# A change to a kernel

A Trainium2 kernel in Tile. Each change is traced through the code before it is run; then its result is given, and at the end why.

## The inputs

From the reference program:

~~~python
kernel_name = 'mk_conv_attn_hybrid_d2_conv_nchw256_7828d5'
~~~

The reference program's inputs, by name, type and shape:

~~~text
x: float32 [8, 256, 32, 32]
L0_conv_w_qkv: float32 [256, 1536]
L0_conv_b_qkv: float32 [1536]
L0_conv_w_out: float32 [512, 256]
L0_conv_b_out: float32 [256]
L1_attn_W: float32 [256, 256]
L1_ffn_router_w: float32 [8, 256]
L1_ffn_w1: float32 [8, 256, 256]
L1_ffn_b1: float32 [8, 256]
L1_ffn_w2: float32 [8, 256, 256]
L1_ffn_b2: float32 [8, 256]
~~~

## The kernel

This version passes the check below.

~~~python
from contextlib import ExitStack
import concourse.bass as bass
import concourse.tile as tile
from concourse import mybir
from concourse.bass import ts
from concourse.masks import make_identity
from concourse._compat import with_exitstack
from concourse.ap import dram_disjoint_views
F32 = mybir.dt.float32
I32 = mybir.dt.int32
AF = mybir.ActivationFunctionType
ALU = mybir.AluOpType
AX = mybir.AxisListType
@with_exitstack
def kernel_body(
    ctx: ExitStack,
    tc: tile.TileContext,
    x: bass.AP,
    w_qkv: bass.AP,
    b_qkv: bass.AP,
    w_out: bass.AP,
    b_out: bass.AP,
    W: bass.AP,
    router_w: bass.AP,
    w1: bass.AP,
    b1: bass.AP,
    w2: bass.AP,
    b2: bass.AP,
    out: bass.AP,
):
    nc = tc.nc
    P = 128
    B, C, S = x.shape
    E, D, FF = w1.shape
    INNER = w_out.shape[0]
    DK = 64
    SCALE = DK ** (-0.5)
    NCC = C // P
    NT = S // P
    NH2 = S // 512
    NPAIR = INNER // P
    NFC = FF // P
    GROUPS = [list(range(B - 1)), [B - 1]]
    R = 2
    BR = R * P
    WROW = NCC * FF + NFC * D + NFC + D
    NWB = 3
    dram = ctx.enter_context(tc.tile_pool(name="dram", bufs=1, space=bass.MemoryType.DRAM))
    const = ctx.enter_context(tc.tile_pool(name="const", bufs=1))
    one = ctx.enter_context(tc.tile_pool(name="one", bufs=1))
    two = ctx.enter_context(tc.tile_pool(name="two", bufs=2))
    four = ctx.enter_context(tc.tile_pool(name="four", bufs=4))
    expp = ctx.enter_context(tc.tile_pool(name="expp", bufs=6))
    small = ctx.enter_context(tc.tile_pool(name="small", bufs=6))
    rowp = ctx.enter_context(tc.tile_pool(name="rowp", bufs=3))
    keep = ctx.enter_context(tc.tile_pool(name="keep", bufs=8))
    ps_big = ctx.enter_context(tc.tile_pool(name="ps_big", bufs=3, space=bass.MemoryType.PSUM))
    ps_acc = ctx.enter_context(tc.tile_pool(name="ps_acc", bufs=2, space=bass.MemoryType.PSUM))
    def big(name):
        return ps_big.tile([P, 1024], F32, tag="big", name=name)
    def acc(name):
        return ps_acc.tile([P, 512], F32, tag="acc", name=name)
    def load_x(b):
        xT = two.tile([P, NCC, S], F32, tag="xT", name=f"xT_{b}")
        nc.sync.dma_start(xT, x[b].rearrange("(cc p) s -> p cc s", p=P))
        return xT
    wqkv = const.tile([P, NCC, 3, INNER], F32, name="wqkv")
    w_raw = one.tile([P, NCC, 3 * INNER], F32, tag="res", name="w_raw")
    next_x = two.tile([P, NCC, S], F32, tag="xT", name="xT_0")
    for cc in range(NCC):
        nc.sync.dma_start(next_x[:, cc, :], x[0, ts(cc, P), :])
        nc.sync.dma_start(w_raw[:, cc, :], w_qkv[ts(cc, P), :])
    for t in (2, 0, 1):
        for cc in range(NCC):
            copy = nc.scalar.copy if cc == 0 else nc.vector.tensor_copy
            copy(
                wqkv[:, cc, t, :].rearrange("p (h d) -> p h d", d=DK),
                w_raw[:, cc, :].rearrange("p (h t d) -> p h t d", t=3, d=DK)[:, :, t, :],
            )
    b_src = b_qkv.rearrange("(h t d) -> t h d", t=3, d=DK)
    b_rows = two.tile([NPAIR, 2, P], F32, tag="xb", name="b_rows")
    for t in range(2):
        nc.sync.dma_start(
            b_rows[:, t, :].rearrange("g (h d) -> g h d", d=DK),
            b_src[t].rearrange("(g h) d -> g h d", h=2),
        )
    b_v = const.tile([P, INNER], F32, name="b_v")
    nc.sync.dma_start(
        b_v.rearrange("p (h d) -> p h d", d=DK), b_src[2].partition_broadcast(P)
    )
    wo = const.tile([P, NPAIR, C], F32, name="wo")
    nc.sync.dma_start(wo, w_out.rearrange("(g p) c -> p g c", p=P))
    b_o = const.tile([P, C], F32, name="b_o")
    nc.sync.dma_start(b_o, b_out.partition_broadcast(P))
    W_rows = two.tile([P, NCC, D], F32, tag="tr", name="W_rows")
    nc.gpsimd.dma_start(W_rows, W.rearrange("(ec p) d -> p ec d", p=P))
    r_rows = two.tile([E, D], F32, tag="hb", name="r_rows")
    nc.gpsimd.dma_start(r_rows, router_w)
    b1_rows = four.tile([E * NFC, P], F32, tag="vs", name="b1_rows")
    nc.gpsimd.dma_start(b1_rows, b1.rearrange("e (fc p) -> (e fc) p", p=P))
    ident = const.tile([P, P], F32, name="ident")
    make_identity(nc, ident)
    rank = const.tile([P, NT, E], F32, name="rank")
    for e in range(E):
        nc.gpsimd.memset(rank[:, :, e : e + 1], float(E - e))
    e_iota = const.tile([P, E], F32, name="e_iota")
    nc.gpsimd.iota(
        e_iota, [[1, E]], base=0, channel_multiplier=0, allow_small_or_imprecise_dtypes=True
    )
    NBMAX = max(2 * len(g) * S // BR + E - 1 for g in GROUPS)
    b_iota = const.tile([P, NBMAX], F32, name="b_iota")
    nc.gpsimd.iota(
        b_iota, [[1, NBMAX]], base=0, channel_multiplier=0, allow_small_or_imprecise_dtypes=True
    )
    p_iota = const.tile([P, 1], F32, name="p_iota")
    nc.gpsimd.iota(
        p_iota, [[1, 1]], base=0, channel_multiplier=1, allow_small_or_imprecise_dtypes=True
    )
    r_iota = const.tile([P, 1], F32, name="r_iota")
    nc.gpsimd.iota(
        r_iota, [[1, 1]], base=0, channel_multiplier=R, allow_small_or_imprecise_dtypes=True
    )
    ones = const.tile([P, P], F32, name="ones")
    nc.gpsimd.memset(ones, 1.0)
    before = const.tile([P, P], F32, name="before")
    nc.gpsimd.affine_select(
        before,
        ones,
        pattern=[[1, P]],
        base=0,
        channel_multiplier=-1,
        compare_op=ALU.is_gt,
        fill=0.0,
    )
    later = const.tile([P, E, NT], F32, name="later")
    nc.gpsimd.memset(later, 1.0)
    nc.gpsimd.memset(later[:, :, 0:1], 0.0)
    wpack = dram.tile([E * P, WROW], F32, name="wpack")
    wbs = [const.tile([P, WROW], F32, name=f"wb_{i}") for i in range(NWB)]
    ps = acc("ps_bqk")
    for t in range(2):
        nc.tensor.transpose(ps[:, ts(t, NPAIR)], b_rows[:, t, :], ident[:NPAIR, :NPAIR])
    b_qk = const.tile([P, 2, NPAIR], F32, name="b_qk")
    nc.vector.tensor_copy(b_qk.rearrange("p t g -> p (t g)"), ps[:, : 2 * NPAIR])
    ps = acc("ps_W")
    for ec in range(NCC):
        for dc in range(NCC):
            nc.tensor.transpose(
                ps[:, dc * D + ec * P : dc * D + (ec + 1) * P], W_rows[:, ec, ts(dc, P)], ident
            )
    WT = const.tile([P, NCC, D], F32, name="WT")
    nc.vector.tensor_copy(WT.rearrange("p dc e -> p (dc e)"), ps)
    ps = acc("ps_r")
    for dc in range(NCC):
        nc.tensor.transpose(ps[:, ts(dc, E)], r_rows[:, ts(dc, P)], ident[:E, :E])
    rT = const.tile([P, NCC, E], F32, name="rT")
    nc.vector.tensor_copy(rT.rearrange("p dc e -> p (dc e)"), ps[:, : NCC * E])
    ps = acc("ps_b1")
    nc.tensor.transpose(ps[:, : E * NFC], b1_rows, ident[: E * NFC, : E * NFC])
    b1T = const.tile([P, E * NFC], F32, name="b1T")
    nc.vector.tensor_copy(b1T, ps[:, : E * NFC])
    def bcast(t, n):
        return t.unsqueeze(2).to_broadcast([P, NT, n])
    def layer_norm(t, dst, eps, name):
        mv = small.tile([P, NT, 2], F32, tag="mv", name=f"mv_{name}")
        for i in range(NT):
            st = small.tile([P, nc.vector.BN_STATS_DIM], F32, tag="st", name=f"st_{name}_{i}")
            nc.vector.bn_stats(st, t[:, i, :])
            nc.vector.bn_aggr(mv[:, i, :], st)
        rstd = small.tile([P, NT], F32, tag="rstd", name=f"rstd_{name}")
        nc.vector.tensor_scalar_add(rstd, mv[:, :, 1], eps)
        nc.scalar.activation(rstd, rstd, AF.Sqrt)
        nc.vector.reciprocal(rstd, rstd)
        for i in range(NT):
            nc.vector.tensor_scalar(
                dst[:, i, :], t[:, i, :], mv[:, i, 0:1], rstd[:, i : i + 1], ALU.subtract, ALU.mult
            )
    def to_channels(t, dst, name):
        for cc in range(NCC):
            pt = big(f"pt_{name}_{cc}")
            for i in range(NT):
                nc.tensor.transpose(pt[:, ts(i, P)], t[:, i, ts(cc, P)], ident)
            nc.vector.tensor_copy(dst[:, cc, :], pt)
    def prepare():
        zero = wbs[0][:, : 2 * D]
        with tc.issue_after(evicted[0, 0, 1].ins):
            nc.vector.memset(zero, 0.0)
        def fill(group):
            per = E * group.cap // (2 * P)
            return [
                nc.sync.dma_start(
                    group.rows.rearrange("(p c r) d -> p c (r d)", p=P, r=2)[:, c : c + 32],
                    zero.unsqueeze(1).to_broadcast([P, 32, 2 * D]),
                )
                for c in range(0, per, 32)
            ]
        first = fill(groups[0])[0]
        with tc.issue_after(first.ins):
            pack()
            for group in groups[1:]:
                fill(group)
    def pack():
        wp = wpack.rearrange("(e p) c -> e p c", p=P)
        for dc in range(NCC):
            nc.sync.dma_start(
                wp[:, :, ts(dc, FF)], w1.rearrange("e (dc p) f -> dc e p f", p=P)[dc]
            )
        at = NCC * FF
        for fc in range(NFC):
            nc.sync.dma_start(
                wp[:, :, at + fc * D : at + (fc + 1) * D],
                w2.rearrange("e (fc p) d -> fc e p d", p=P)[fc],
            )
        at += NFC * D
        nc.sync.dma_start(
            wpack.rearrange("(e p) c -> p e c", p=P)[:, :, at : at + NFC],
            b1T.rearrange("p (e fc) -> p e fc", fc=NFC),
        )
        at += NFC
        for e in range(E):
            nc.sync.dma_start(wp[e, :, at : at + D], b2[e].partition_broadcast(P))
    evicted = {}
    def project(b, xT, g, t):
        pq = big(f"pqk_{b}_{g}_{t}")
        for cc in range(NCC):
            for n in range(NH2):
                nc.tensor.matmul(
                    pq[:, ts(n, 512)],
                    wqkv[:, cc, t, ts(g, P)],
                    xT[:, cc, ts(n, 512)],
                    start=(cc == 0),
                    stop=(cc == NCC - 1),
                )
        dst = two.tile([P, S], F32, tag=f"qk{t}", name=f"qk{t}_{b}_{g}")
        evicted[b, g, t] = nc.vector.tensor_scalar(
            dst, pq, b_qk[:, t, g : g + 1], SCALE if t == 0 else 1.0, ALU.add, ALU.mult
        )
        return dst
    def values(b, xT):
        v = one.tile([P, NT, INNER], F32, tag="v", name=f"v_{b}")
        for i in range(0, NT, 2):
            pv = big(f"pv_{b}_{i}")
            for j in range(2):
                for cc in range(NCC):
                    nc.tensor.matmul(
                        pv[:, ts(j, 512)],
                        xT[:, cc, ts(i + j, P)],
                        wqkv[:, cc, 2, :],
                        start=(cc == 0),
                        stop=(cc == NCC - 1),
                    )
            for j in range(2):
                nc.vector.tensor_add(v[:, i + j, :], pv[:, ts(j, 512)], b_v)
        return v
    def layer0(b, xT, between):
        v = values(b, xT)
        res = one.tile([P, NPAIR, S], F32, tag="res", name=f"res_{b}")
        qks = [[project(b, xT, 0, t) for t in range(2)]]
        if b == 0:
            prepare()
        steps = [(g, j) for g in range(NPAIR) for j in range(NT)]
        LAG = 2
        pss, exps, sums, vss = {}, {}, {}, {}
        po = None
        def score(at, h, n):
            g, j = steps[at]
            q, k = qks[g]
            if n == 0:
                pss[at, h] = big(f"psc_{b}_{g}_{j}_{h}")
            r = slice(h * DK, (h + 1) * DK)
            nc.tensor.matmul(
                pss[at, h][:, ts(n, 512)], k[r, ts(j, P)], q[r, ts(n, 512)], start=True, stop=True
            )
        def soften(at, h):
            g, j = steps[at]
            ps = pss.pop((at, h))
            if h == 0:
                sums[at] = small.tile([P, 2], F32, tag="sums", name=f"sums_{b}_{g}_{j}")
            nmax = small.tile([P, 1], F32, tag="nmax", name=f"nmax_{b}_{g}_{j}_{h}")
            nc.vector.tensor_reduce(nmax, ps, AX.X, ALU.max, negate=True)
            ex = expp.tile([P, 1024], F32, tag="exps", name=f"ex_{b}_{g}_{j}_{h}")
            nc.scalar.activation(
                ex, ps, AF.Exp, bias=nmax, scale=1.0, accum_out=sums[at][:, h : h + 1]
            )
            exps[at, h] = ex
            if h == 1:
                rs = small.tile([P, 2], F32, tag="rs", name=f"rs_{b}_{g}_{j}")
                nc.vector.reciprocal(rs, sums.pop(at))
                vs = four.tile([P, 2, DK], F32, tag="vs", name=f"vs_{b}_{g}_{j}")
                nc.vector.tensor_mul(
                    vs,
                    v[:, j, ts(g, P)].rearrange("p (h d) -> p h d", d=DK),
                    rs.unsqueeze(2).to_broadcast([P, 2, DK]),
                )
                vss[at] = vs
        def gather_values(at):
            nonlocal po
            g, j = steps[at]
            if j == 0:
                po = [acc(f"po_{b}_{g}_{n}") for n in range(NH2)]
            vs = vss.pop(at)
            exs = [exps.pop((at, h)) for h in range(2)]
            for n in range(NH2):
                for h in range(2):
                    nc.tensor.matmul(
                        po[n][h * DK : (h + 1) * DK, :],
                        vs[:, h, :],
                        exs[h][:, ts(n, 512)],
                        start=(j == 0),
                        stop=(j == NT - 1),
                    )
            if j == NT - 1:
                for n in range(NH2):
                    nc.scalar.copy(res[:, g, ts(n, 512)], po[n])
        last = len(steps) - 1
        for at in range(last + LAG + 1):
            if at <= last:
                score(at, 0, 0)
            if 0 < at <= last + 1:
                score(at - 1, 1, 1)
                soften(at - 1, 1)
            if at <= last:
                score(at, 0, 1)
                score(at, 1, 0)
                soften(at, 0)
            if at >= LAG:
                gather_values(at - LAG)
            if at <= last:
                g, j = steps[at]
                if j == NT - 1:
                    for group, item in between[g]:
                        results(group, [item])
                if g + 1 < NPAIR and j in (3, 5):
                    if j == 3:
                        qks.append([])
                    qks[g + 1].append(project(b, xT, g + 1, len(qks[g + 1])))
        t1 = one.tile([P, NT, C], F32, tag="t1", name=f"t1_{b}")
        for i in range(NT):
            pr = acc(f"pr_{b}_{i}")
            for g in range(NPAIR):
                nc.tensor.matmul(
                    pr[:, :C], res[:, g, ts(i, P)], wo[:, g, :], start=(g == 0), stop=False
                )
            for cc in range(NCC):
                nc.tensor.matmul(
                    pr[:, ts(cc, P)], xT[:, cc, ts(i, P)], ident, start=False, stop=(cc == NCC - 1)
                )
            nc.vector.tensor_add(t1[:, i, :], pr[:, :C], b_o)
        return t1
    def attend(b, t1):
        n1 = one.tile([P, NT, D], F32, tag="n", name=f"n1_{b}")
        layer_norm(t1, n1, 1e-5, f"a{b}")
        nT = one.tile([P, NCC, S], F32, tag="nT", name=f"nT_{b}")
        to_channels(n1, nT, f"n1_{b}")
        xa = one.tile([P, NCC, S], F32, tag="xa", name=f"xa_{b}")
        for ec in range(NCC):
            px = big(f"px_{b}_{ec}")
            for dc in range(NCC):
                for n in range(NH2):
                    nc.tensor.matmul(
                        px[:, ts(n, 512)],
                        WT[:, dc, ts(ec, P)],
                        nT[:, dc, ts(n, 512)],
                        start=(dc == 0),
                        stop=(dc == NCC - 1),
                    )
            nc.vector.tensor_copy(xa[:, ec, :], px)
        t2 = t1
        def scores(i):
            psc = big(f"ps1_{b}_{i}")
            for ec in range(NCC):
                for n in range(NH2):
                    nc.tensor.matmul(
                        psc[:, ts(n, 512)],
                        xa[:, ec, ts(i, P)],
                        nT[:, ec, ts(n, 512)],
                        start=(ec == 0),
                        stop=(ec == NCC - 1),
                    )
            nmax = small.tile([P, 1], F32, tag="nmax", name=f"nmax1_{b}_{i}")
            nc.vector.tensor_reduce(nmax, psc, AX.X, ALU.max, negate=True)
            ex = expp.tile([P, 1024], F32, tag="exps", name=f"ex1_{b}_{i}")
            ssum = small.tile([P, 1], F32, tag="ssum", name=f"ssum_{b}_{i}")
            nc.scalar.activation(ex, psc, AF.Exp, bias=nmax, scale=1.0, accum_out=ssum)
            return ex, ssum
        def mix(i, ex, ssum):
            pt = big(f"pa_{b}_{i}")
            for m in range(NT):
                nc.tensor.transpose(pt[:, ts(m, P)], ex[:, ts(m, P)], ident)
            aT = two.tile([P, S], F32, tag="tr", name=f"aT_{b}_{i}")
            nc.vector.tensor_copy(aT, pt)
            py = acc(f"py_{b}_{i}")
            for m in range(NT):
                nc.tensor.matmul(
                    py[:, :D], aT[:, ts(m, P)], n1[:, m, :], start=(m == 0), stop=(m == NT - 1)
                )
            rs = small.tile([P, 1], F32, tag="rs1", name=f"rs1_{b}_{i}")
            nc.vector.reciprocal(rs, ssum)
            nc.vector.scalar_tensor_tensor(
                t2[:, i, :], py[:, :D], rs, t1[:, i, :], ALU.mult, ALU.add
            )
        pending = None
        for i in range(NT):
            now = (i, *scores(i))
            if pending is not None:
                mix(*pending)
            pending = now
        mix(*pending)
        return t2
    def gates(b, nT):
        pl = acc(f"pl_{b}")
        for i in range(NT):
            for dc in range(NCC):
                nc.tensor.matmul(
                    pl[:, ts(i, E)],
                    nT[:, dc, ts(i, P)],
                    rT[:, dc, :],
                    start=(dc == 0),
                    stop=(dc == NCC - 1),
                )
        def tmp(tag):
            return small.tile([P, NT, E], F32, tag=tag, name=f"{tag}_{b}", bufs=1)
        def col(tag):
            return small.tile([P, NT], F32, tag=tag, name=f"{tag}_{b}", bufs=1)
        pl3 = pl[:, : NT * E].rearrange("p (i e) -> p i e", e=E)
        m = col("g_m")
        nc.vector.tensor_reduce(m, pl3, AX.X, ALU.max)
        p = tmp("g_p")
        nc.vector.tensor_sub(p, pl3, bcast(m, E))
        nc.scalar.activation(p, p, AF.Exp)
        z = col("g_z")
        nc.vector.tensor_reduce(z, p, AX.X, ALU.add)
        nc.vector.reciprocal(z, z)
        nc.vector.tensor_mul(p, p, bcast(z, E))
        def first_of_max(src, tag):
            top, best = col(f"{tag}_top"), col(f"{tag}_best")
            hot = tmp(f"{tag}_hot")
            nc.vector.tensor_reduce(top, src, AX.X, ALU.max)
            nc.vector.tensor_tensor(hot, src, bcast(top, E), ALU.is_equal)
            nc.vector.tensor_mul(hot, hot, rank)
            nc.vector.tensor_reduce(best, hot, AX.X, ALU.max)
            nc.vector.tensor_tensor(hot, hot, bcast(best, E), ALU.is_equal)
            return top, hot
        top1, hot1 = first_of_max(p, "g_1")
        rest = tmp("g_rest")
        nc.vector.scalar_tensor_tensor(rest, hot1, -2.0, p, ALU.mult, ALU.add)
        top2, hot2 = first_of_max(rest, "g_2")
        total = col("g_total")
        nc.vector.tensor_add(total, top1, top2)
        nc.vector.tensor_scalar_max(total, total, 1e-12)
        nc.vector.reciprocal(total, total)
        gate = keep.tile([P, 2, NT], F32, tag="gate", name=f"gate_{b}")
        nc.vector.tensor_mul(gate[:, 0], top1, total)
        nc.vector.tensor_mul(gate[:, 1], top2, total)
        return gate, (hot1, hot2)
    class Group:
        def __init__(self, n, items):
            self.n, self.items = n, items
            self.cap = len(items) * S
            self.nb = 2 * self.cap // BR + E - 1
            self.rows = dram.tile([E * self.cap, D], F32, name=f"rows_{n}")
            self.views = dram_disjoint_views(self.rows, 2 * NT * len(items))
            self.y = dram.tile([self.nb * BR, D], F32, name=f"y_{n}")
            self.sums = [dram.tile([P, NT, D], F32, name=f"sums_{b}") for b in items]
            self.counts = None
            self.kept = {}
    groups = [Group(n, items) for n, items in enumerate(GROUPS)]
    def dispatch(b, t2, group):
        n2 = one.tile([P, NT, D], F32, tag="n", name=f"n2_{b}")
        layer_norm(t2, n2, 1e-5, f"f{b}")
        nT = one.tile([P, NCC, S], F32, tag="nT", name=f"n2T_{b}")
        to_channels(n2, nT, f"n2_{b}")
        gate, hots = gates(b, nT)
        def tmp(tag):
            return small.tile([P, NT, E], F32, tag=tag, name=f"{tag}_{b}", bufs=1)
        both = tmp("d_both")
        nc.vector.tensor_add(both, hots[0], hots[1])
        pc = acc(f"pc_{b}")
        flat = both.rearrange("p i e -> p (i e)")
        nc.tensor.matmul(pc[:, : NT * E], before, flat, start=True, stop=True)
        pn = acc(f"pn_{b}")
        nc.tensor.matmul(pn[:, : NT * E], ones, flat, start=True, stop=True)
        per = small.tile([P, E, NT], F32, tag="d_per", name=f"d_per_{b}", bufs=1)
        nc.vector.tensor_copy(per, pn[:, : NT * E].rearrange("p (i e) -> p e i", e=E))
        upto = small.tile([P, E, NT], F32, tag="d_upto", name=f"d_upto_{b}", bufs=1)
        nc.vector.tensor_tensor_scan(
            upto.rearrange("p e i -> p (e i)"),
            later.rearrange("p e i -> p (e i)"),
            per.rearrange("p e i -> p (e i)"),
            0.0,
            ALU.mult,
            ALU.add,
        )
        rows = tmp("d_rows")
        nc.vector.tensor_sub(rows.rearrange("p i e -> p e i"), upto, per)
        nc.vector.tensor_add(
            rows, rows, pc[:, : NT * E].rearrange("p (i e) -> p i e", e=E)
        )
        counts = keep.tile([P, E], F32, tag="counts", name=f"counts_{b}")
        if group.counts is None:
            nc.vector.tensor_copy(counts, upto[:, :, NT - 1])
        else:
            nc.vector.tensor_add(
                rows, rows, group.counts.unsqueeze(1).to_broadcast([P, NT, E])
            )
            nc.vector.tensor_add(counts, group.counts, upto[:, :, NT - 1])
        group.counts = counts
        kept = []
        for k in range(2):
            hot = hots[k]
            sel = tmp("d_sel")
            nc.vector.tensor_mul(sel, hot, rows)
            row = keep.tile([P, NT], F32, tag=f"row{k}", name=f"row{k}_{b}")
            nc.vector.tensor_reduce(row, sel, AX.X, ALU.add)
            nc.vector.tensor_mul(sel, hot, e_iota.unsqueeze(1).to_broadcast([P, NT, E]))
            exp = keep.tile([P, NT], F32, tag=f"exp{k}", name=f"exp{k}_{b}")
            nc.vector.tensor_reduce(exp, sel, AX.X, ALU.add)
            to = small.tile([P, NT], F32, tag="d_to", name=f"d_to_{b}_{k}", bufs=2)
            nc.vector.scalar_tensor_tensor(to, exp, float(group.cap), row, ALU.mult, ALU.add)
            at = small.tile([P, NT], I32, tag="d_at", name=f"d_at_{b}_{k}", bufs=2)
            nc.vector.tensor_copy(at, to)
            kept.append((row, exp, at))
        for i in range(NT):
            for k in range(2):
                at = kept[k][2]
                view = group.views[2 * (NT * group.items.index(b) + i) + k]
                nc.gpsimd.indirect_dma_start(
                    out=view[:, :],
                    out_offset=bass.IndirectOffsetOnAxis(ap=at[:, i : i + 1], axis=0),
                    in_=n2[:, i, :],
                    in_offset=None,
                )
        nc.gpsimd.tensor_add(t2, t2, n2)
        nc.sync.dma_start(group.sums[group.items.index(b)], t2)
        group.kept[b] = gate, [(row, exp) for row, exp, _ in kept]
    def plan(group):
        n, nb, cap = group.n, group.nb, group.cap
        counts = group.counts
        steps = cap // BR
        def tmp(tag, shape, dtype=F32):
            return small.tile([P, *shape], dtype, tag=tag, name=f"{tag}_{n}", bufs=1)
        below = tmp("p_below", [E, steps])
        edge = tmp("p_edge", [steps])
        nc.vector.tensor_scalar_mul(edge, b_iota[:, :steps], float(BR))
        nc.vector.tensor_tensor(
            below,
            counts.unsqueeze(2).to_broadcast([P, E, steps]),
            edge.unsqueeze(1).to_broadcast([P, E, steps]),
            ALU.is_gt,
        )
        blocks = tmp("p_blocks", [E])
        nc.vector.tensor_reduce(blocks, below, AX.X, ALU.add)
        ends = tmp("p_ends", [E])
        nc.vector.tensor_tensor_scan(ends, ones[:, :E], blocks, 0.0, ALU.mult, ALU.add)
        first = keep.tile([P, E], F32, tag="first", name=f"first_{n}", bufs=2)
        nc.vector.tensor_sub(first, ends, blocks)
        mine = tmp("p_mine", [nb, E])
        of = b_iota[:, :nb].unsqueeze(2).to_broadcast([P, nb, E])
        nc.vector.tensor_tensor(
            mine, of, ends.unsqueeze(1).to_broadcast([P, nb, E]), ALU.is_ge
        )
        e_of = tmp("p_e", [nb])
        nc.vector.tensor_reduce(e_of, mine, AX.X, ALU.add)
        nc.vector.tensor_scalar_min(e_of, e_of, float(E - 1))
        nc.vector.tensor_tensor(
            mine,
            e_of.unsqueeze(2).to_broadcast([P, nb, E]),
            e_iota.unsqueeze(1).to_broadcast([P, nb, E]),
            ALU.is_equal,
        )
        base = tmp("p_base", [E])
        nc.vector.tensor_scalar(base, first, -float(BR), r_iota, ALU.mult, ALU.add)
        work = tmp("p_work", [nb, E])
        lo, hi = tmp("p_lo", [nb]), tmp("p_hi", [nb])
        nc.vector.tensor_mul(work, mine, base.unsqueeze(1).to_broadcast([P, nb, E]))
        nc.vector.tensor_reduce(lo, work, AX.X, ALU.add)
        nc.vector.scalar_tensor_tensor(lo, b_iota[:, :nb], float(BR), lo, ALU.mult, ALU.add)
        nc.vector.tensor_scalar_min(lo, lo, float(cap - R))
        nc.vector.scalar_tensor_tensor(lo, e_of, float(cap), lo, ALU.mult, ALU.add)
        row_at = keep.tile([P, NBMAX], I32, tag="row_at", name=f"row_at_{n}", bufs=2)
        nc.vector.tensor_copy(row_at[:, :nb], lo)
        nc.vector.tensor_scalar(hi, e_of, float(P), p_iota, ALU.mult, ALU.add)
        same = tmp("p_same", [nb])
        nc.vector.tensor_tensor(
            same[:, NWB:], e_of[:, NWB:], e_of[:, : nb - NWB], ALU.is_equal
        )
        nc.vector.scalar_tensor_tensor(
            hi[:, NWB:], same[:, NWB:], float(E * P), hi[:, NWB:], ALU.mult, ALU.add
        )
        w_at = keep.tile([P, NBMAX], I32, tag="w_at", name=f"w_at_{n}", bufs=2)
        nc.vector.tensor_copy(w_at[:, :nb], hi)
        for b in group.items:
            gate, kept = group.kept[b]
            ats = []
            for k, (row, exp) in enumerate(kept):
                hot = small.tile([P, NT, E], F32, tag="d_sel", name=f"p_hot_{b}_{k}", bufs=1)
                nc.vector.tensor_tensor(
                    hot,
                    exp.unsqueeze(2).to_broadcast([P, NT, E]),
                    e_iota.unsqueeze(1).to_broadcast([P, NT, E]),
                    ALU.is_equal,
                )
                nc.vector.tensor_mul(
                    hot, hot, first.unsqueeze(1).to_broadcast([P, NT, E])
                )
                to = small.tile([P, NT], F32, tag="d_to", name=f"p_to_{b}_{k}", bufs=2)
                nc.vector.tensor_reduce(to, hot, AX.X, ALU.add)
                nc.vector.scalar_tensor_tensor(to, to, float(BR), row, ALU.mult, ALU.add)
                at = keep.tile([P, NT], I32, tag=f"yat{k}", name=f"yat{k}_{b}")
                nc.vector.tensor_copy(at, to)
                ats.append(at)
            group.kept[b] = gate, ats
        return row_at, w_at
    def experts(group):
        n = group.n
        row_at, w_at = plan(group)
        def fetch(b):
            wb = wbs[b % NWB]
            nc.gpsimd.indirect_dma_start(
                out=wb[:, :],
                out_offset=None,
                in_=wpack[:, :],
                in_offset=bass.IndirectOffsetOnAxis(ap=w_at[:, b : b + 1], axis=0),
                bounds_check=E * P - 1,
                oob_is_err=False,
            )
            xr = rowp.tile([P, R, D], F32, tag="xr", name=f"xr_{n}_{b}")
            nc.gpsimd.indirect_dma_start(
                out=xr.rearrange("p r d -> p (r d)"),
                out_offset=None,
                in_=group.rows[:, :],
                in_offset=bass.IndirectOffsetOnAxis(ap=row_at[:, b : b + 1], axis=0),
            )
            px = big(f"px_{n}_{b}")
            for dc in range(NCC):
                for r in range(R):
                    nc.tensor.transpose(px[:, ts(dc * R + r, P)], xr[:, r, ts(dc, P)], ident)
            xb = two.tile([P, NCC, BR], F32, tag="xb", name=f"xb_{n}_{b}")
            nc.vector.tensor_copy(xb.rearrange("p c t -> p (c t)"), px[:, : NCC * BR])
            return xb
        def hidden(b, xb):
            wb = wbs[b % NWB]
            ph = big(f"ph_{n}_{b}")
            for fc in range(NFC):
                for dc in range(NCC):
                    nc.tensor.matmul(
                        ph[:, ts(fc, BR)],
                        wb[:, dc * FF + fc * P : dc * FF + (fc + 1) * P],
                        xb[:, dc, :],
                        start=(dc == 0),
                        stop=(dc == NCC - 1),
                    )
            hT = two.tile([P, NFC, BR], F32, tag="hb", name=f"hb_{n}_{b}")
            at = NCC * FF + NFC * D
            for fc in range(NFC):
                nc.scalar.activation(
                    hT[:, fc, :],
                    ph[:, ts(fc, BR)],
                    AF.Gelu,
                    bias=wb[:, at + fc : at + fc + 1],
                    scale=1.0,
                )
            return hT
        def collect(b, hT):
            wb = wbs[b % NWB]
            py = acc(f"pe_{n}_{b}")
            at = NCC * FF
            for r in range(R):
                for fc in range(NFC):
                    nc.tensor.matmul(
                        py[:, ts(r, D)],
                        hT[:, fc, ts(r, P)],
                        wb[:, at + fc * D : at + (fc + 1) * D],
                        start=(fc == 0),
                        stop=(fc == NFC - 1),
                    )
            at += NFC * D + NFC
            yb = two.tile([P, R, D], F32, tag="yb", name=f"yb_{n}_{b}")
            nc.vector.tensor_add(
                yb,
                py.rearrange("p (r d) -> p r d", d=D),
                wb[:, at : at + D].unsqueeze(1).to_broadcast([P, R, D]),
            )
            nc.sync.dma_start(group.y[ts(b, BR), :].rearrange("(p r) d -> p r d", r=R), yb)
        line = [None, None]
        for b in range(group.nb + 2):
            if line[1] is not None:
                collect(*line[1])
            line[1] = (line[0][0], hidden(*line[0])) if line[0] is not None else None
            line[0] = (b, fetch(b)) if b < group.nb else None
    def results(group, items):
        for b in items:
            gate, ats = group.kept[b]
            sums = group.sums[group.items.index(b)]
            total = one.tile([P, NT, D], F32, tag="n", name=f"o_{b}")
            nc.sync.dma_start(total, sums)
            for i in range(NT):
                for k in range(2):
                    yk = four.tile([P, D], F32, tag="yk", name=f"yk{k}_{b}_{i}")
                    nc.gpsimd.indirect_dma_start(
                        out=yk[:, :],
                        out_offset=None,
                        in_=group.y[:, :],
                        in_offset=bass.IndirectOffsetOnAxis(ap=ats[k][:, i : i + 1], axis=0),
                    )
                    nc.vector.scalar_tensor_tensor(
                        total[:, i, :],
                        yk,
                        gate[:, k, i : i + 1],
                        total[:, i, :],
                        ALU.mult,
                        ALU.add,
                    )
            for cc in range(NCC):
                pt = big(f"pout_{b}_{cc}")
                for i in range(NT):
                    nc.tensor.transpose(pt[:, ts(i, P)], total[:, i, ts(cc, P)], ident)
                oT = two.tile([P, S], F32, tag="tr", name=f"oT_{b}_{cc}")
                nc.scalar.copy(oT, pt)
                nc.sync.dma_start(out[b, ts(cc, P), :], oT)
    waiting = []
    for b in range(B):
        group = next(g for g in groups if b in g.items)
        xT = next_x
        if b + 1 < B:
            next_x = load_x(b + 1)
        between = [[] for _ in range(NPAIR)]
        for g in waiting:
            experts(g)
            for at, item in enumerate(g.items):
                between[at * NPAIR // len(g.items)].append((g, item))
        t1 = layer0(b, xT, between)
        t2 = attend(b, t1)
        dispatch(b, t2, group)
        waiting = [group] if b == group.items[-1] else []
    for g in waiting:
        experts(g)
        results(g, g.items)
_INS = [
    "x",
    "L0_conv_w_qkv",
    "L0_conv_b_qkv",
    "L0_conv_w_out",
    "L0_conv_b_out",
    "L1_attn_W",
    "L1_ffn_router_w",
    "L1_ffn_w1",
    "L1_ffn_b1",
    "L1_ffn_w2",
    "L1_ffn_b2",
]
def kernel(**inputs):
    import numpy as _np
    import concourse.bacc as _bacc
    from concourse.bass_utils import run_bass_kernel_spmd as _run
    nc = _bacc.Bacc("TRN2", target_bir_lowering=False, num_devices=1)
    shape = inputs["x"].shape
    flat = (shape[0], shape[1], shape[2] * shape[3])
    arrays, args = {}, []
    for name in _INS:
        a = _np.ascontiguousarray(inputs[name])
        if name == "x":
            a = a.reshape(flat)
        arrays[f"in_{name}_dram"] = a
        args.append(
            nc.dram_tensor(
                f"in_{name}_dram", a.shape, mybir.dt.from_np(a.dtype), kind="ExternalInput"
            ).ap()
        )
    args.append(nc.dram_tensor("out_0_dram", flat, F32, kind="ExternalOutput").ap())
    with tile.TileContext(nc) as tc:
        kernel_body(tc, *args)
    r = _run(nc, [arrays], core_ids=[0])
    return r.results[0]["out_0_dram"].reshape(shape)
~~~

## The check

Each version is built for the chip and then run in the instruction-level simulator with its race detector on. The run must end, and the outputs must be finite and agree with the reference within bounds. A version can fail by a data race, a semaphore race, a deadlock, NaN or inf, wrong values, a read of memory that it has not written, or a refusal by the build. The simulator fills memory that was never written with NaN and refuses most reads of bytes that still belong to an earlier tile. Tile gives a tile its slot at its first write; tiles of one tag take their slots in the order in which the code first writes them, while other ready work may be reordered; a deadlock over slots is found when the kernel is built. The race detector takes semaphore waits and drains, with what follows from them, as order. Queue order serves between TensorE's matmuls and transposes, except in the row-tile case below; on another engine it does not order a compute instruction's write after an earlier compute instruction's read, whatever the distance. It also counts as data races, when nothing orders them, two engines on one PSUM bank and 32-partition quadrant, reads included; two matmuls from different row tiles of one tiling mode into one bank and quadrant; and two Pool instructions in which different Q7 cores both read or both write the same 16 partitions, the cores being counted from each operand's start partition. A wait on an engine's compute instruction covers its earlier compute instructions. Most reads of SBUF or PSUM bytes last written under another tensor's name are refused, padding included.

## Change 1, to the kernel above

~~~diff
--- before.py
+++ after.py
@@ -1,4 +1,4 @@
-from contextlib import ExitStack
+from contextlib import ExitStack, nullcontext
 import concourse.bass as bass
 import concourse.tile as tile
 from concourse import mybir
@@ -43,6 +43,8 @@
     GROUPS = [list(range(B - 1)), [B - 1]]
     R = 2
     BR = R * P
+    RW = D + 4
+    NOWHERE = 0.0
     WROW = NCC * FF + NFC * D + NFC + D
     NWB = 3
     dram = ctx.enter_context(tc.tile_pool(name="dram", bufs=1, space=bass.MemoryType.DRAM))
@@ -116,9 +118,9 @@
     nc.gpsimd.iota(
         p_iota, [[1, 1]], base=0, channel_multiplier=1, allow_small_or_imprecise_dtypes=True
     )
-    r_iota = const.tile([P, 1], F32, name="r_iota")
+    t_iota = const.tile([P, NT], F32, name="t_iota")
     nc.gpsimd.iota(
-        r_iota, [[1, 1]], base=0, channel_multiplier=R, allow_small_or_imprecise_dtypes=True
+        t_iota, [[2 * P, NT]], base=0, channel_multiplier=2, allow_small_or_imprecise_dtypes=True
     )
     ones = const.tile([P, P], F32, name="ones")
     nc.gpsimd.memset(ones, 1.0)
@@ -182,15 +184,17 @@
                 nc.tensor.transpose(pt[:, ts(i, P)], t[:, i, ts(cc, P)], ident)
             nc.vector.tensor_copy(dst[:, cc, :], pt)
     def prepare():
-        zero = wbs[0][:, : 2 * D]
+        none = wbs[0][:, : 2 * RW]
         with tc.issue_after(evicted[0, 0, 1].ins):
-            nc.vector.memset(zero, 0.0)
+            nc.vector.memset(none, 0.0)
+            for r in range(2):
+                nc.vector.memset(none[:, r * RW + D : r * RW + D + 1], NOWHERE)
         def fill(group):
             per = E * group.cap // (2 * P)
             return [
                 nc.sync.dma_start(
                     group.rows.rearrange("(p c r) d -> p c (r d)", p=P, r=2)[:, c : c + 32],
-                    zero.unsqueeze(1).to_broadcast([P, 32, 2 * D]),
+                    none.unsqueeze(1).to_broadcast([P, 32, 2 * RW]),
                 )
                 for c in range(0, per, 32)
             ]
@@ -252,12 +256,14 @@
             for j in range(2):
                 nc.vector.tensor_add(v[:, i + j, :], pv[:, ts(j, 512)], b_v)
         return v
-    def layer0(b, xT, between):
+    def begin(b, xT):
         v = values(b, xT)
-        res = one.tile([P, NPAIR, S], F32, tag="res", name=f"res_{b}")
         qks = [[project(b, xT, 0, t) for t in range(2)]]
         if b == 0:
             prepare()
+        return v, qks
+    def layer0(b, xT, v, qks):
+        res = one.tile([P, NPAIR, S], F32, tag="res", name=f"res_{b}")
         steps = [(g, j) for g in range(NPAIR) for j in range(NT)]
         LAG = 2
         pss, exps, sums, vss = {}, {}, {}, {}
@@ -327,9 +333,6 @@
                 gather_values(at - LAG)
             if at <= last:
                 g, j = steps[at]
-                if j == NT - 1:
-                    for group, item in between[g]:
-                        results(group, [item])
                 if g + 1 < NPAIR and j in (3, 5):
                     if j == 3:
                         qks.append([])
@@ -348,7 +351,7 @@
             nc.vector.tensor_add(t1[:, i, :], pr[:, :C], b_o)
         return t1
     def attend(b, t1):
-        n1 = one.tile([P, NT, D], F32, tag="n", name=f"n1_{b}")
+        n1 = one.tile([P, NT, RW], F32, tag="n", name=f"n1_{b}")[:, :, :D]
         layer_norm(t1, n1, 1e-5, f"a{b}")
         nT = one.tile([P, NCC, S], F32, tag="nT", name=f"nT_{b}")
         to_channels(n1, nT, f"n1_{b}")
@@ -407,7 +410,7 @@
             pending = now
         mix(*pending)
         return t2
-    def gates(b, nT):
+    def gate_logits(b, nT):
         pl = acc(f"pl_{b}")
         for i in range(NT):
             for dc in range(NCC):
@@ -418,6 +421,8 @@
                     start=(dc == 0),
                     stop=(dc == NCC - 1),
                 )
+        return pl
+    def gates(b, pl):
         def tmp(tag):
             return small.tile([P, NT, E], F32, tag=tag, name=f"{tag}_{b}", bufs=1)
         def col(tag):
@@ -458,19 +463,24 @@
             self.n, self.items = n, items
             self.cap = len(items) * S
             self.nb = 2 * self.cap // BR + E - 1
-            self.rows = dram.tile([E * self.cap, D], F32, name=f"rows_{n}")
+            self.rows = dram.tile([E * self.cap, RW], F32, name=f"rows_{n}")
             self.views = dram_disjoint_views(self.rows, 2 * NT * len(items))
-            self.y = dram.tile([self.nb * BR, D], F32, name=f"y_{n}")
+            self.y = dram.tile([2 * self.cap, D], F32, name=f"y_{n}")
+            self.y_views = dram_disjoint_views(self.y, R * self.nb)
             self.sums = [dram.tile([P, NT, D], F32, name=f"sums_{b}") for b in items]
             self.counts = None
             self.kept = {}
     groups = [Group(n, items) for n, items in enumerate(GROUPS)]
-    def dispatch(b, t2, group):
-        n2 = one.tile([P, NT, D], F32, tag="n", name=f"n2_{b}")
+    def norm_tokens(b, t2):
+        rows2 = one.tile([P, NT, RW], F32, tag="n", name=f"n2_{b}")
+        n2 = rows2[:, :, :D]
         layer_norm(t2, n2, 1e-5, f"f{b}")
         nT = one.tile([P, NCC, S], F32, tag="nT", name=f"n2T_{b}")
         to_channels(n2, nT, f"n2_{b}")
-        gate, hots = gates(b, nT)
+        return t2, rows2, gate_logits(b, nT)
+    def dispatch(b, t2, rows2, pl, group):
+        n2 = rows2[:, :, :D]
+        gate, hots = gates(b, pl)
         def tmp(tag):
             return small.tile([P, NT, E], F32, tag=tag, name=f"{tag}_{b}", bufs=1)
         both = tmp("d_both")
@@ -505,34 +515,40 @@
             )
             nc.vector.tensor_add(counts, group.counts, upto[:, :, NT - 1])
         group.counts = counts
-        kept = []
+        item = group.items.index(b)
+        nc.vector.tensor_scalar_add(
+            rows2[:, :, D : D + 1], t_iota.unsqueeze(2), float(2 * S * item)
+        )
+        ats = []
         for k in range(2):
             hot = hots[k]
             sel = tmp("d_sel")
             nc.vector.tensor_mul(sel, hot, rows)
-            row = keep.tile([P, NT], F32, tag=f"row{k}", name=f"row{k}_{b}")
+            row = small.tile([P, NT], F32, tag="d_row", name=f"d_row_{b}_{k}", bufs=2)
             nc.vector.tensor_reduce(row, sel, AX.X, ALU.add)
             nc.vector.tensor_mul(sel, hot, e_iota.unsqueeze(1).to_broadcast([P, NT, E]))
-            exp = keep.tile([P, NT], F32, tag=f"exp{k}", name=f"exp{k}_{b}")
+            exp = small.tile([P, NT], F32, tag="d_exp", name=f"d_exp_{b}_{k}", bufs=2)
             nc.vector.tensor_reduce(exp, sel, AX.X, ALU.add)
+            if k == 0:
+                nc.vector.tensor_copy(rows2[:, :, D + 1 : D + 2], exp.unsqueeze(2))
+                nc.vector.memset(rows2[:, :, D + 2 : RW], 0.0)
             to = small.tile([P, NT], F32, tag="d_to", name=f"d_to_{b}_{k}", bufs=2)
             nc.vector.scalar_tensor_tensor(to, exp, float(group.cap), row, ALU.mult, ALU.add)
             at = small.tile([P, NT], I32, tag="d_at", name=f"d_at_{b}_{k}", bufs=2)
             nc.vector.tensor_copy(at, to)
-            kept.append((row, exp, at))
+            ats.append(at)
         for i in range(NT):
             for k in range(2):
-                at = kept[k][2]
-                view = group.views[2 * (NT * group.items.index(b) + i) + k]
+                view = group.views[2 * (NT * item + i) + k]
                 nc.gpsimd.indirect_dma_start(
                     out=view[:, :],
-                    out_offset=bass.IndirectOffsetOnAxis(ap=at[:, i : i + 1], axis=0),
-                    in_=n2[:, i, :],
+                    out_offset=bass.IndirectOffsetOnAxis(ap=ats[k][:, i : i + 1], axis=0),
+                    in_=rows2[:, i, :],
                     in_offset=None,
                 )
         nc.gpsimd.tensor_add(t2, t2, n2)
-        nc.sync.dma_start(group.sums[group.items.index(b)], t2)
-        group.kept[b] = gate, [(row, exp) for row, exp, _ in kept]
+        nc.sync.dma_start(group.sums[item], t2)
+        group.kept[b] = gate
     def plan(group):
         n, nb, cap = group.n, group.nb, group.cap
         counts = group.counts
@@ -552,14 +568,14 @@
         nc.vector.tensor_reduce(blocks, below, AX.X, ALU.add)
         ends = tmp("p_ends", [E])
         nc.vector.tensor_tensor_scan(ends, ones[:, :E], blocks, 0.0, ALU.mult, ALU.add)
-        first = keep.tile([P, E], F32, tag="first", name=f"first_{n}", bufs=2)
+        first = tmp("p_first", [E])
         nc.vector.tensor_sub(first, ends, blocks)
         mine = tmp("p_mine", [nb, E])
         of = b_iota[:, :nb].unsqueeze(2).to_broadcast([P, nb, E])
         nc.vector.tensor_tensor(
             mine, of, ends.unsqueeze(1).to_broadcast([P, nb, E]), ALU.is_ge
         )
-        e_of = tmp("p_e", [nb])
+        e_of = keep.tile([P, NBMAX], F32, tag="e_of", name=f"e_of_{n}", bufs=2)[:, :nb]
         nc.vector.tensor_reduce(e_of, mine, AX.X, ALU.add)
         nc.vector.tensor_scalar_min(e_of, e_of, float(E - 1))
         nc.vector.tensor_tensor(
@@ -569,13 +585,13 @@
             ALU.is_equal,
         )
         base = tmp("p_base", [E])
-        nc.vector.tensor_scalar(base, first, -float(BR), r_iota, ALU.mult, ALU.add)
+        nc.vector.tensor_scalar_mul(base, first, -float(BR))
         work = tmp("p_work", [nb, E])
         lo, hi = tmp("p_lo", [nb]), tmp("p_hi", [nb])
         nc.vector.tensor_mul(work, mine, base.unsqueeze(1).to_broadcast([P, nb, E]))
         nc.vector.tensor_reduce(lo, work, AX.X, ALU.add)
         nc.vector.scalar_tensor_tensor(lo, b_iota[:, :nb], float(BR), lo, ALU.mult, ALU.add)
-        nc.vector.tensor_scalar_min(lo, lo, float(cap - R))
+        nc.vector.tensor_scalar_min(lo, lo, float(cap - BR))
         nc.vector.scalar_tensor_tensor(lo, e_of, float(cap), lo, ALU.mult, ALU.add)
         row_at = keep.tile([P, NBMAX], I32, tag="row_at", name=f"row_at_{n}", bufs=2)
         nc.vector.tensor_copy(row_at[:, :nb], lo)
@@ -589,31 +605,11 @@
         )
         w_at = keep.tile([P, NBMAX], I32, tag="w_at", name=f"w_at_{n}", bufs=2)
         nc.vector.tensor_copy(w_at[:, :nb], hi)
-        for b in group.items:
-            gate, kept = group.kept[b]
-            ats = []
-            for k, (row, exp) in enumerate(kept):
-                hot = small.tile([P, NT, E], F32, tag="d_sel", name=f"p_hot_{b}_{k}", bufs=1)
-                nc.vector.tensor_tensor(
-                    hot,
-                    exp.unsqueeze(2).to_broadcast([P, NT, E]),
-                    e_iota.unsqueeze(1).to_broadcast([P, NT, E]),
-                    ALU.is_equal,
-                )
-                nc.vector.tensor_mul(
-                    hot, hot, first.unsqueeze(1).to_broadcast([P, NT, E])
-                )
-                to = small.tile([P, NT], F32, tag="d_to", name=f"p_to_{b}_{k}", bufs=2)
-                nc.vector.tensor_reduce(to, hot, AX.X, ALU.add)
-                nc.vector.scalar_tensor_tensor(to, to, float(BR), row, ALU.mult, ALU.add)
-                at = keep.tile([P, NT], I32, tag=f"yat{k}", name=f"yat{k}_{b}")
-                nc.vector.tensor_copy(at, to)
-                ats.append(at)
-            group.kept[b] = gate, ats
-        return row_at, w_at
+        return row_at, w_at, e_of
     def experts(group):
         n = group.n
-        row_at, w_at = plan(group)
+        row_at, w_at, e_of = plan(group)
+        loads = []
         def fetch(b):
             wb = wbs[b % NWB]
             nc.gpsimd.indirect_dma_start(
@@ -624,12 +620,23 @@
                 bounds_check=E * P - 1,
                 oob_is_err=False,
             )
-            xr = rowp.tile([P, R, D], F32, tag="xr", name=f"xr_{n}_{b}")
-            nc.gpsimd.indirect_dma_start(
-                out=xr.rearrange("p r d -> p (r d)"),
-                out_offset=None,
-                in_=group.rows[:, :],
-                in_offset=bass.IndirectOffsetOnAxis(ap=row_at[:, b : b + 1], axis=0),
+            with tc.issue_after(loads[-1]) if loads else nullcontext():
+                row = nc.sync.value_load(
+                    row_at[0:1, b : b + 1], min_val=0, max_val=E * group.cap - BR
+                )
+            xr = rowp.tile([P, R, RW], F32, tag="xr", name=f"xr_{n}_{b}")
+            load = nc.sync.dma_start(
+                xr, group.rows[bass.ds(row, BR), :].rearrange("(p r) d -> p r d", r=R)
+            )
+            loads.append(load.ins)
+            to = small.tile([P, R], I32, tag="y_to", name=f"y_to_{n}_{b}")
+            nc.vector.scalar_tensor_tensor(
+                to.unsqueeze(2),
+                xr[:, :, D + 1 : D + 2],
+                e_of[:, b : b + 1],
+                xr[:, :, D : D + 1],
+                ALU.is_equal,
+                ALU.add,
             )
             px = big(f"px_{n}_{b}")
             for dc in range(NCC):
@@ -637,8 +644,8 @@
                     nc.tensor.transpose(px[:, ts(dc * R + r, P)], xr[:, r, ts(dc, P)], ident)
             xb = two.tile([P, NCC, BR], F32, tag="xb", name=f"xb_{n}_{b}")
             nc.vector.tensor_copy(xb.rearrange("p c t -> p (c t)"), px[:, : NCC * BR])
-            return xb
-        def hidden(b, xb):
+            return xb, to
+        def hidden(b, xb, to):
             wb = wbs[b % NWB]
             ph = big(f"ph_{n}_{b}")
             for fc in range(NFC):
@@ -660,8 +667,8 @@
                     bias=wb[:, at + fc : at + fc + 1],
                     scale=1.0,
                 )
-            return hT
-        def collect(b, hT):
+            return hT, to
+        def collect(b, hT, to):
             wb = wbs[b % NWB]
             py = acc(f"pe_{n}_{b}")
             at = NCC * FF
@@ -681,31 +688,35 @@
                 py.rearrange("p (r d) -> p r d", d=D),
                 wb[:, at : at + D].unsqueeze(1).to_broadcast([P, R, D]),
             )
-            nc.sync.dma_start(group.y[ts(b, BR), :].rearrange("(p r) d -> p r d", r=R), yb)
+            for r in range(R):
+                nc.gpsimd.indirect_dma_start(
+                    out=group.y_views[R * b + r][:, :],
+                    out_offset=bass.IndirectOffsetOnAxis(ap=to[:, r : r + 1], axis=0),
+                    in_=yb[:, r, :],
+                    in_offset=None,
+                    bounds_check=2 * group.cap - 1,
+                    oob_is_err=False,
+                )
         line = [None, None]
         for b in range(group.nb + 2):
             if line[1] is not None:
                 collect(*line[1])
-            line[1] = (line[0][0], hidden(*line[0])) if line[0] is not None else None
-            line[0] = (b, fetch(b)) if b < group.nb else None
+            line[1] = (line[0][0], *hidden(*line[0])) if line[0] is not None else None
+            line[0] = (b, *fetch(b)) if b < group.nb else None
     def results(group, items):
         for b in items:
-            gate, ats = group.kept[b]
-            sums = group.sums[group.items.index(b)]
-            total = one.tile([P, NT, D], F32, tag="n", name=f"o_{b}")
-            nc.sync.dma_start(total, sums)
+            gate = group.kept[b]
+            item = group.items.index(b)
+            total = one.tile([P, NT, RW], F32, tag="n", name=f"o_{b}")[:, :, :D]
+            nc.sync.dma_start(total, group.sums[item])
+            places = group.y.rearrange("(i p k) d -> i p k d", p=P, k=2)
             for i in range(NT):
+                yk = two.tile([P, 2, D], F32, tag="yk", name=f"yk_{b}_{i}")
+                nc.sync.dma_start(yk, places[NT * item + i])
                 for k in range(2):
-                    yk = four.tile([P, D], F32, tag="yk", name=f"yk{k}_{b}_{i}")
-                    nc.gpsimd.indirect_dma_start(
-                        out=yk[:, :],
-                        out_offset=None,
-                        in_=group.y[:, :],
-                        in_offset=bass.IndirectOffsetOnAxis(ap=ats[k][:, i : i + 1], axis=0),
-                    )
                     nc.vector.scalar_tensor_tensor(
                         total[:, i, :],
-                        yk,
+                        yk[:, 1 - k, :],
                         gate[:, k, i : i + 1],
                         total[:, i, :],
                         ALU.mult,
@@ -718,20 +729,23 @@
                 oT = two.tile([P, S], F32, tag="tr", name=f"oT_{b}_{cc}")
                 nc.scalar.copy(oT, pt)
                 nc.sync.dma_start(out[b, ts(cc, P), :], oT)
+    begun = begin(0, next_x)
     waiting = []
     for b in range(B):
         group = next(g for g in groups if b in g.items)
         xT = next_x
         if b + 1 < B:
             next_x = load_x(b + 1)
-        between = [[] for _ in range(NPAIR)]
+        t1 = layer0(b, xT, *begun)
         for g in waiting:
             experts(g)
-            for at, item in enumerate(g.items):
-                between[at * NPAIR // len(g.items)].append((g, item))
-        t1 = layer0(b, xT, between)
         t2 = attend(b, t1)
-        dispatch(b, t2, group)
+        normed = norm_tokens(b, t2)
+        if b + 1 < B:
+            begun = begin(b + 1, next_x)
+        dispatch(b, *normed, group)
+        for g in waiting:
+            results(g, g.items)
         waiting = [group] if b == group.items[-1] else []
     for g in waiting:
         experts(g)
~~~

### Trace

1. Hunks in order.
   - `nullcontext` import; new constants `RW = D + 4` and `NOWHERE = 0.0`.
   - `r_iota` becomes `t_iota` `[P, NT]`, value 2·(128·i + p).
   - `prepare` fills `rows` with `none`, 2·RW wide, and column D gets `NOWHERE`.
   - `layer0` is split into `begin` (values, first q/k, prepare) and the rest; `results` leaves `layer0`.
   - Tag `n` tiles widen to RW; `gates` is split into `gate_logits` and `gates`.
   - `rows` becomes `[E*cap, RW]`; `y` becomes `[2*cap, D]` with `y_views`.
   - `dispatch` writes columns D to RW-1 of `rows2` and scatters full RW rows.
   - `plan` drops `yat`, keeps `e_of`, and clamps `lo` at cap - BR.
   - `fetch` uses a `value_load` and a plain DMA, and computes `to` (tag `y_to`, 6 slots).
   - `collect` scatters `yb` by `to`, with `bounds_check=2 * group.cap - 1`.
   - `results` reads `places` densely; the main loop is reordered.

2. Space. `t_iota` is 4·NT - 4 bytes per partition wider than `r_iota`, with NT = S/128, before its slot is padded. The `n` tile adds 16·NT bytes, `xr` adds 3·2·16 = 96 bytes, and `y_to` adds small slots. `yk` goes from 4·D·4 to 2·2·D·4 bytes, which is equal. Several `keep` tags are removed. The additions are small.

3. Are all added columns of `rows2` written before the scatter? Column D comes from `tensor_scalar_add(rows2[:, :, D : D + 1], t_iota...)`, D+1 from the `tensor_copy` of `exp` at k == 0, and D+2 to RW-1 from the `memset`. Columns 0 to D-1 come from `layer_norm`. All four precede the `indirect_dma_start` loop under the same tile, so no unwritten byte leaves.

4. Do the addresses agree for a real token? Token 128·i + p of item `item` carries 2·S·item + 2·(128·i + p) in column D and its top expert in D+1. In `fetch`, `to` = (D+1 == `e_of[b]`) + column D. Its top-1 block gives an odd place and its top-2 block an even one. `results` reads `places[NT * item + i]`, whose row is ((NT·item + i)·128 + p)·2 + k, and takes `yk[:, 1 - k, :]`, so gate 0 meets the odd place. The addressing is consistent. Values stay far below 2^24, so fp32 holds them exactly. Each of the 2·cap places has a real writer, so `y` is fully covered.

5. Row base. `lo` = min(BR·(b - first), cap - BR) + e·cap. For a block holding counted rows, BR·(b - first) is a multiple of BR below cap, hence at most cap - BR, and the clamp does not move it. `max_val=E * group.cap - BR` matches the largest value. The view `(p r) d -> p r d` gives `xr` BR rows inside the expert's region, so the bounds hold.

6. Slots. `pl` (tag `acc`, 2 slots) is held across `begin(b + 1)`, which takes only `big` tiles; `gates` then reads it before `pc` and `pn` are written. `v` and `qk` for b+1 are written after `layer0(b)` has finished emitting their readers. `n` goes n1, n2, then `o_`, with n2's scatter and `tensor_add` emitted before `results`. `y_to` lives from `fetch(b)` to `collect(b)` two trips later, at most three tiles of six slots. `load_x(1)` takes the second `xT` slot. No cycle appears in these.

7. Engines. `value_load` reads SBUF on the sync queue, and the load uses the register there. `issue_after(loads[-1])` only points back to an earlier load. The new VectorE instructions have SBUF operands starting at partition 0. `yb[:, r, :]` is an SBUF source for GpSimd's indirect DMA, and the Trainium skill assigns indirect DMA to that engine. These close.

8. What happens to rows that no token fills? `prepare` writes zeros to `none` and then `memset(none[:, r * RW + D : r * RW + D + 1], NOWHERE)`, also 0.0. A filler row thus has column D = 0 and D+1 = 0. In `fetch`, `to` = (0 == e) + 0, which is 1 for expert 0 and 0 for every other expert. The `collect` scatter drops only indices above 2·cap - 1; 0 and 1 are in range. Does anything else mask fillers? The loop over `r` sends all 128 rows of each half, and `results` applies no mask. Nothing closes it.

9. Run by hand. Total assignments are 2·cap and `nb` = 2·cap/BR + E - 1. Blocks in use are the sum of the rounded-up counts; they leave filler in the last block of nearly every expert, and any unused trailing block gets e_of = E-1 and rows past that expert's count. Token 0 of the group (i = 0, p = 0, item 0) has rank 0 in both its experts, so its real outputs to `y[0]` and `y[1]` come from each expert's first block.
   - Expert 0, first block: `y[1]` gets token 0's value only if its top expert is 0. Filler in expert 0's last block writes `y[1]` too.
   - A middle expert's last block writes filler to `y[0]`, repeatedly within one DMA.
   - The last block, b = nb - 1, belongs to expert E-1 and sends its fillers to `y[0]`.
   The filler value is that expert applied to a zero row: gelu(b1)·w2 + b2, finite and unrelated to token 0.

10. Could order rescue it? Token 0's own top-2 write to `y[0]` is emitted at or before the last filler block. Where one DMA repeats an index, the Trainium skill says only one writer's data is kept. `y_views` declares these scatters disjoint, so Tile has no stated reason to order them. Real data could survive only by a lucky landing order. The overlap is also an unordered write pair on `y[0]` between scatters if run-time indices are compared; the printed lines do not show whether they are.

11. Weighing. Addressing, clamps, slots and coverage hold for real tokens. The fault is the in-range sentinel: token 0 of each group gets gate[1] times a filler output in place of its second expert's, and possibly its first expert's too, across all D channels. The numbers stay finite. A race report on the same rows is the second possibility, since the views assert disjointness. The forecast is wrong values.

Verdict before the run: it gives wrong values (chance of passing: 4 in 100).

### Result

The version failed with a data race.

~~~text
RaceCondition: Single-core race (core 0)
WRITE(y_0_170) without proper synchronization with prior op WRITE(y_0_170) that updates DMASW0_49 to 288, but this WRITE only waited on DMASW0_49 >= 272. Both are SDMA packets (numbered per (queue, engine) ring, over the whole run, in the order their producers registered them): prior is packets on SWDGE queue 0 (qPoolDynamic) engines 9,10,11,12,13,14,15 (#136 on engine 0); current is packets on SWDGE queue 0 (qPoolDynamic) engines 9,10,11,12,13,14,15 (#137 on engine 0): the two DMAs spray these bytes over their engines differently (or the simulator does not know which engine moves which byte o [cut]
Prior Instruction I-11562 :  PL DMACopy wait:S[DVE_49]>=2228 out=[dt.float32@y_0_170_set:[[256, 14336], [1, 256]]] in=[dt.float32@yb_0_6_11558_set:[[512, 128], [1, 256]], dt.int32@y_to_0_6_11500_set:[[2, 128], [1, 1]], R[Pool_val_14335_11560]] queue=qPoolDynamic mode=Copy oob_is_err=False cce_op=AluOpType.bypass single_packet=False ant_dge_precooked=False  update:S[DMASW0_49]+=16
Current Instruction I-11565 :  PL DMACopy wait:S[DMASW1_49]>=272 out=[dt.float32@y_0_170_set:[[256, 14336], [1, 256]]] in=[dt.float32@yb_0_6_11558_set+256:[[512, 128], [1, 256]], dt.int32@y_to_0_6_11500_set+1:[[2, 128], [1, 1]], R[Pool_val_14335_11563]] queue=qPoolDynamic mode=Copy oob_is_err=False cce_op=AluOpType.bypass single_packet=False ant_dge_precooked=False  update:S[DMASW1_49]+=16
~~~

## Trying a fix

Steps 8 and 10 found it. I-11562 and I-11565 are block 6's r = 0 and r = 1 scatters into `y_0_170`; the latter waited for DMASW0_49 >= 272, not 288. `NOWHERE` must exceed the printed bound 14335. The message is cut.

~~~diff
--- before.py
+++ after.py
@@ -45,5 +45,5 @@
     BR = R * P
     RW = D + 4
-    NOWHERE = 0.0
+    NOWHERE = float(2 * B * S)
     WROW = NCC * FF + NFC * D + NFC + D
     NWB = 3
~~~

Both groups have a cap below B * S, so a filler index of 2 * B * S, or one more, lies past `2 * group.cap - 1` and is dropped; real places stay distinct. The value is exact in fp32 and int32. The risk left is a trailing block clamped onto counted rows under very skewed routing, which would repeat real places, or another ordering fault that the first race hid. Both look less likely than a pass. Chance of passing: 85 in 100.

The patched version passed the check.

The run confirms that dropping the fillers removes the race and that the values agree on these inputs; the patched version was not run on a chip. It cures the fault, adds no wait and gives up no part of the change. One place remains: `nc.vector.tensor_scalar_min(lo, lo, float(cap - BR))` would let a trailing block send counted rows a second time if the last expert holds more than cap - BR of them.

## Why change 1 failed

The deciding rule is the check's: two DMAs' writes of the same bytes need an order that follows from semaphore waits or drains, and `y_views` gave Tile no cause to add a wait. A chip would be harmed: the Trainium skill says that nothing orders DMAs across the 16 engines, and filler output can replace token 0's results. Before the change, `group.y[ts(b, BR), :]` gave each block its own rows, so fillers hit no token's place.

The trace in hindsight. Steps 8 and 9 reached the cause; steps 10 and 11 ranked its symptom wrongly. Step 10 named "an unordered write pair on `y[0]`", then left it at "the printed lines do not show whether they are" compared, and step 11 put wrong values first.

The check's own text says that semaphore waits and drains, with what follows from them, give order. Step 10 itself read `y_views` as giving Tile no reason to order the scatters. The detector reports while the run goes on; the output comparison comes after it. The runs settle what step 10 left open. Both reported scatters name the whole of `y_0_170` as their output, and the patch changes only the fillers' indices, so the detector goes by the run-time indices. A partly filled block with fillers in both halves is therefore enough for a data race.

Step 9 traced fillers across blocks but never took r = 0 against r = 1 of one block. The `(p r) d` view puts trailing fillers in both, and that is the pair reported. Waits between the scatters alone would not have cured the kernel: a filler from a later block would then land after token 0's result and replace it.

To carry over. When scatters go through views declared disjoint, check that padding rows' run-time indices are dropped by the bounds check or name places that nothing else writes, in both halves of one block too. If in-range indices repeat across scatters that no wait orders, forecast the race ahead of the wrong values.
